# A change to a kernel

A Trainium2 kernel in raw Bass. Each change is traced through the code before it is run; then its result is given, and at the end why.

## The inputs

From the reference program:

~~~python
kernel_name = 'mk_conv_preact_d1_conv_nchw128_r4_14a504'
_drawn_inputs = setup_inputs
def setup_inputs(seed: int=0):
    np.random.seed(seed)
    _w = jnp.asarray
    def _rec_inputs():
        import jax
        import jax.numpy as jnp
        _gk = jax.random.key(seed)
        x = -0.0003957 + 1 * jax.random.normal(jax.random.fold_in(_gk, 1), (32, 32, 56, 56), jnp.float32)
        return x
    x = _rec_inputs()
    def _L0_conv_setup():
        import jax, jax.numpy as jnp
        import numpy as np
        DILATED_KS = (7, 7)
        SCALING = 1.0
        GROUPS = 1
        STRIDE = (1, 1)
        PADDING = (3, 3)
        def construct_kernel(weight, P):
            Hk, Wk = DILATED_KS
            lim_h, lim_w = (Hk // 2, Wk // 2)
            O, Cg, K = weight.shape
            ph = jnp.clip(P[0] * SCALING, -lim_h, lim_h) + lim_h
            pw = jnp.clip(P[1] * SCALING, -lim_w, lim_w) + lim_w
            ih = jnp.floor(ph).astype(jnp.int32)
            iw = jnp.floor(pw).astype(jnp.int32)
            rh = ph - ih
            rw = pw - iw
            cidx = jnp.broadcast_to(jnp.arange(Cg)[:, None], (Cg, K))
            kern = jnp.zeros((O, Cg, Hk, Wk), dtype=weight.dtype)
            corners = [(0, 0, (1 - rh) * (1 - rw)), (0, 1, (1 - rh) * rw), (1, 0, rh * (1 - rw)), (1, 1, rh * rw)]
            for di, dj, frac in corners:
                kern = kern.at[:, cidx, ih + di, iw + dj].add(weight * frac[None], mode='drop')
            return kern
        key = jax.random.key(seed)
        k1, k2, k3, k4 = jax.random.split(key, 4)
        x = jax.random.normal(k1, (32, 32, 56, 56), dtype=jnp.float32)
        weight = jax.random.normal(k2, (32, 32, 9), dtype=jnp.float32) * 0.05
        P = jax.random.normal(k3, (2, 32, 9), dtype=jnp.float32)
        bias = jax.random.normal(k4, (32,), dtype=jnp.float32) * 0.05
        return {'x': x, 'weight': weight, 'P': P, 'bias': bias}
    _L0_conv_all = _L0_conv_setup()
    _L0_conv_in = {k: v for k, v in _L0_conv_all.items() if k in ('weight', 'P', 'bias')}
    del _L0_conv_all
    return {'x': x, 'L0_conv_weight': _L0_conv_in['weight'], 'L0_conv_P': _L0_conv_in['P'], 'L0_conv_bias': _L0_conv_in['bias']}
def setup_inputs(seed=0):
    import zlib
    import numpy as np
    out = dict(_drawn_inputs(seed))
    spreads = {}
    factors = {}
    for name, (base, spread) in spreads.items():
        noise = np.random.default_rng([zlib.crc32(name.encode()), seed]).standard_normal(out[name].shape)
        drawn = base * np.exp(spread * noise) if base else spread * noise
        out[name] = jnp.asarray(drawn.astype(out[name].dtype))
    for name, factor in factors.items():
        out[name] = (out[name] * factor).astype(out[name].dtype)
    return out
~~~

## The kernel

This version passes the check below.

~~~python
import concourse.bass as bass
from concourse import mybir
from contextlib import ExitStack
BATCH, CH, SIDE = 32, 32, 56
TAPS = 7
POINTS = 9
GROUPS = 4
ROWS = SIDE // GROUPS
PER = 2
UNITS = BATCH // PER
LINES = PER * ROWS
PLANE = ROWS * SIDE
PAD = TAPS // 2
WPAD = 64
QW = SIDE // 4
QS = QW + 1
QP = 16
N = LINES * QW
V = 12
VO = V * CH
X_SCALE = 256.0
W_SCALE = 2048.0
EPS = 1e-5
RING = 4
BANKS = 6
STREAMS = [(1, 0), (1, 1), (1, 2), (0, 0), (0, 1), (0, 2), (2, 0), (2, 1), (2, 2)]
NS = len(STREAMS)
SUMMED = {(1, 0): 1, (1, 2): 2, (1, 1): 3, (0, 1): 4, (2, 1): 5}
STEP_OF = [3, 2, 4, 6, 5, 7, 9, 8, 10]
PREP = 10
NEWTON = 5
DMA = 16
LOAD = PER * GROUPS * DMA
def build(nc, x, weight, P, bias, out):
    fp32 = mybir.dt.float32
    fp16 = mybir.dt.float16
    i32 = mybir.dt.int32
    ALU = mybir.AluOpType
    ACT = mybir.ActivationFunctionType
    AX = mybir.AxisListType
    ctx = ExitStack()
    with ctx:
        def sb(name, shape, dt):
            return ctx.enter_context(nc.sbuf_tensor(name, shape, dt))
        def sem(name):
            return ctx.enter_context(nc.semaphore(name))
        xraw = sb("xraw", [128, RING * PER, PLANE], fp32)
        junk = sb("junk", [128, 2, PER, PLANE], fp16)
        xn = sb("xn", [128, LINES, WPAD], fp32)
        d = sb("d", [128, 2, LINES, WPAD // 2], fp32)
        e = sb("e", [128, 3, 2, LINES, QP], fp32)
        xhi = sb("xhi", [128, 2, NS, PER, ROWS, QP], fp16)
        xlo = sb("xlo", [128, 2, NS, PER, ROWS, QP], fp16)
        late = sb("late", [128, 9 * N + PER * PLANE], fp32)
        middle = late[:, 0:3 * N].rearrange("p (j n) -> p j n", j=3)
        pair = late[:, 3 * N:9 * N].rearrange("p (j n) -> p j n", j=6)
        part = late[:, 9 * N:9 * N + 4 * N].rearrange("p (k n) -> p k n", k=4)
        prod = late[:, 0:2 * TAPS * CH * POINTS].rearrange("p (a o k) -> p a o k", o=CH, k=POINTS)
        result = sb("result", [128, 2, PER * PLANE], fp32)
        fold = sb("fold", [128, 128], fp32)
        xsum = sb("xsum", [128, PER], fp32)
        negmean = sb("negmean", [128, PER], fp32)
        ssq = sb("ssq", [128, PER], fp32)
        var = sb("var", [128, PER], fp32)
        std = sb("std", [128, PER], fp32)
        rinv = sb("rinv", [128, PER], fp32)
        rtmp = sb("rtmp", [128, PER], fp32)
        scale = sb("scale", [128, PER], fp32)
        ident = sb("ident", [128, 128], fp32)
        ones = sb("ones", [1, 128], fp32)
        pts = sb("pts", [128, 2, POINTS], fp32)
        wnat = sb("wnat", [CH, GROUPS, CH * POINTS], fp32)
        coloff = sb("coloff", [128, 2], fp32)
        hath = sb("hath", [128, TAPS, POINTS], fp32)
        hatw = sb("hatw", [128, 2, POINTS], fp32)
        hat2 = sb("hat2", [128, 2, TAPS, POINTS], fp32)
        kern = sb("kern", [128, 2, TAPS * CH], fp32)
        filt = sb("filt", [128, 3, 4, VO], fp32)
        filtsum = result[:, :, :].rearrange("p a n -> p (a n)")[:, 0:6 * VO].rearrange(
            "p (i q v) -> p i q v", i=3, q=2)
        whi = sb("whi", [128, 3, 3, 2, VO], fp16)
        wlo = sb("wlo", [128, 3, 3, 2, VO], fp16)
        wmax = sb("wmax", [CH, 1], fp32)
        srow = sb("srow", [1, 4], fp32)
        unused = sb("unused", [1, 1], fp32)
        scales = sb("scales", [128, 2], fp32)
        biascol = sb("biascol", [128, 1], fp32)
        banks = [ctx.enter_context(nc.psum_tensor(f"bank{k}", [128, 512], fp32)) for k in range(BANKS)]
        mean_ps = ctx.enter_context(nc.psum_tensor("mean_ps", [128, 512], fp32))
        var_ps = ctx.enter_context(nc.psum_tensor("var_ps", [128, 512], fp32))
        x_loaded = [sem("x_loaded_even"), sem("x_loaded_odd")]
        stored = [sem("stored_even"), sem("stored_odd")]
        points_loaded = sem("points_loaded")
        weights_loaded = sem("weights_loaded")
        weights_turned = sem("weights_turned")
        bias_loaded = sem("bias_loaded")
        spread_by_sync = sem("spread_by_sync")
        spread_by_pool = sem("spread_by_pool")
        sum_ready = sem("sum_ready")
        mean_in_psum = sem("mean_in_psum")
        negmean_ready = sem("negmean_ready")
        ssq_ready = sem("ssq_ready")
        var_in_psum = sem("var_in_psum")
        var_ready = sem("var_ready")
        std_ready = sem("std_ready")
        newton = sem("newton")
        prepared = sem("prepared")
        hi_ready = sem("hi_ready")
        lo_ready = sem("lo_ready")
        conv_done = sem("conv_done")
        middle_ready = sem("middle_ready")
        pair_ready = sem("pair_ready")
        image_added = sem("image_added")
        final_added = sem("final_added")
        fold_built = sem("fold_built")
        ident_built = sem("ident_built")
        ones_built = sem("ones_built")
        coloff_built = sem("coloff_built")
        filt_zeroed = sem("filt_zeroed")
        xn_zeroed = sem("xn_zeroed")
        hats = sem("hats")
        wmax_ready = sem("wmax_ready")
        wmax_row = sem("wmax_row")
        srow_step = sem("srow_step")
        scales_in_psum = sem("scales_in_psum")
        scales_ready = sem("scales_ready")
        kern_ready = sem("kern_ready")
        filt_summed = sem("filt_summed")
        whi_ready = sem("whi_ready")
        wlo_ready = sem("wlo_ready")
        block = ctx.enter_context(nc.Block())
        def image(r, m):
            return xraw[:, r * PER + m, :]
        def dram_rows(t, u, m, g):
            return t[bass.ds(u * PER + m, 1), :, g::GROUPS, :].rearrange("m c n w -> (m c) n w")
        def stream(s):
            i, j = STREAMS[s]
            if j != 1:
                return e[:, i, j // 2, :, 0:width(s)]
            if i == 1:
                return xn[:, :, 3:4 * width(s):4]
            return d[:, i // 2, :, 1:2 * width(s):2]
        def width(s):
            return QS - 1 if STREAMS[s] in ((1, 1), (1, 2), (2, 1), (2, 2)) else QS
        def split(t, par, s):
            return t[:, par, s, :, :, 0:width(s)]
        def as_images(ap):
            return ap.rearrange("p (m n) w -> p m n w", m=PER)
        def filter_of(i, j):
            return filtsum[:, i, :, :] if j == 1 else filt[:, i, j // 2::2, :]
        def spread(queue, pieces, done):
            queue.wait_ge(filt_zeroed, 1)
            queue.wait_ge(kern_ready, 1)
            for g, q in pieces:
                queue.dma_start(filt[32 * g:32 * g + 32, 0:3:2, q, (g + 1) * CH:(g + 1 + TAPS) * CH],
                                kern[32 * q:32 * q + 32, :, :]).then_inc(done, DMA)
        pieces = [(g, q) for g in range(GROUPS) for q in range(GROUPS)]
        by_pool = 6
        @block.sync
        def _(sp):
            def load(u, r):
                for m in range(PER):
                    for g in range(GROUPS):
                        sp.dma_start(image(r, m)[32 * g:32 * g + 32, :].rearrange("c (n w) -> c n w", w=SIDE),
                                     dram_rows(x, u, m, g)).then_inc(x_loaded[r % 2], DMA)
            def store(u, par):
                for m in range(PER):
                    for g in range(GROUPS):
                        sp.dma_start(dram_rows(out, u, m, g),
                                     result[32 * g:32 * g + 32, par, PLANE * m:PLANE * (m + 1)].rearrange(
                                         "c (n w) -> c n w", w=SIDE)).then_inc(stored[par], DMA)
            load(0, 0)
            load(1, 1)
            spread(sp, pieces[by_pool:], spread_by_sync)
            sp.wait_ge(sum_ready, 1)
            load(2, 2)
            sp.wait_ge(sum_ready, 2)
            load(3, 3)
            with sp.Fori(0, UNITS // RING - 1) as it:
                for h in range(RING):
                    u = it * RING + h
                    sp.wait_ge(final_added, 4 * u + 8)
                    store(u, h % 2)
                    sp.wait_ge(sum_ready, u + 3)
                    load(u + RING, h)
            for u in range(UNITS - RING, UNITS):
                sp.wait_ge(final_added, 4 * u + 8)
                store(u, u % 2)
            for par in range(2):
                sp.wait_ge(stored[par], LOAD * (UNITS // 2))
        @block.scalar
        def _(act):
            act.dma_start(wnat[:, :, :], weight.rearrange("o (a c) k -> o a (c k)", a=1)
                          .broadcast_to([CH, GROUPS, CH * POINTS])).then_inc(weights_loaded, DMA)
            for t in range(2):
                act.dma_start(pts[:, t, :], P[t:t + 1, :, :].broadcast_to([GROUPS, CH, POINTS])
                              ).then_inc(points_loaded, DMA)
            act.dma_start(biascol[:, :], bias.rearrange("(a c b) -> a c b", a=1, b=1)
                          .broadcast_to([GROUPS, CH, 1])).then_inc(bias_loaded, DMA)
            act.wait_ge(ones_built, 1)
            act.activation(unused[:, :], ones[:, 0:1], ACT.Sqrt)
            def sums(u, r, nth):
                act.wait_ge(x_loaded[r % 2], LOAD * (nth + 1))
                act.wait_ge(mean_in_psum, u)
                for m in range(PER):
                    last = act.activation(junk[:, r % 2, m, :], image(r, m), ACT.Identity, accum_out=xsum[:, m:m + 1])
                last.then_inc(sum_ready, 1)
            def squares(u, r):
                act.wait_ge(negmean_ready, u + 1)
                for m in range(PER):
                    last = act.activation(junk[:, r % 2, m, :], image(r, m), ACT.Square, bias=negmean[:, m:m + 1],
                                          accum_out=ssq[:, m:m + 1])
                last.then_inc(ssq_ready, 1)
            def root(u):
                act.wait_ge(var_ready, u + 1)
                act.activation(std[:, :], var[:, :], ACT.Sqrt).then_inc(std_ready, 1)
            def high(u, par, s):
                act.wait_ge(prepared, PREP * u + STEP_OF[s])
                act.activation(split(xhi, par, s), as_images(stream(s)), ACT.Copy).then_inc(hi_ready, 1)
            def step(u, h, nth, streams, stats):
                def mid(j):
                    act.wait_ge(conv_done, NS * u + j + 1)
                    act.wait_ge(pair_ready, 6 * u + 4 + j)
                    act.activation(middle[:, j, :], banks[(NS * h + j) % BANKS][:, 0:N], ACT.Identity,
                                   bias=biascol[:, 0:1] if j == 1 else 0.0,
                                   scale=scales[:, 1:2]).then_inc(middle_ready, 1)
                if stats:
                    sums(u + 2, (h + 2) % RING, nth)
                for j in range(3):
                    mid(j)
                    if streams:
                        for s in range(3 * j, 3 * j + 3):
                            high(u + 1, 1 - h % 2, s)
                if stats:
                    squares(u + 2, (h + 2) % RING)
                    root(u + 2)
            sums(0, 0, 0)
            sums(1, 1, 0)
            squares(0, 0)
            root(0)
            for s in range(NS):
                high(0, 0, s)
                if s == 3:
                    squares(1, 1)
            act.wait_ge(scales_ready, 1)
            act.wait_ge(spread_by_sync, (GROUPS * GROUPS - by_pool) * DMA)
            act.wait_ge(spread_by_pool, by_pool * DMA)
            for n, (i, j) in enumerate(STREAMS):
                if n == 5:
                    root(1)
                if (i, j) in SUMMED:
                    act.wait_ge(filt_summed, SUMMED[i, j])
                act.activation(whi[:, i, j, :, :], filter_of(i, j), ACT.Copy, scale=scales[:, 0:1]
                               ).then_inc(whi_ready, 1)
            act.wait_ge(bias_loaded, DMA)
            with act.Fori(0, UNITS // RING - 1) as it:
                for h in range(RING):
                    step(it * RING + h, h, it * (RING // 2) + (h // 2 + 1), True, True)
            for h in range(RING):
                u = UNITS - RING + h
                step(u, h, u // 2 + 1, u + 1 < UNITS, u + 2 < UNITS)
        @block.vector
        def _(dve):
            def mean(u):
                dve.wait_ge(mean_in_psum, u + 1)
                dve.tensor_copy(negmean[:, :], mean_ps[:, 0:PER]).then_inc(negmean_ready, 1)
            def rstd(u):
                dve.wait_ge(var_in_psum, u + 1)
                dve.tensor_scalar(var[:, :], var_ps[:, 0:PER], -1.0, EPS, ALU.mult, ALU.add).then_inc(var_ready, 1)
                dve.wait_ge(std_ready, u + 1)
                k = NEWTON * u
                dve.reciprocal(rinv[:, :], std[:, :]).then_inc(newton, 1)
                dve.wait_ge(newton, k + 1)
                dve.tensor_tensor(rtmp[:, :], rinv[:, :], rinv[:, :], ALU.mult).then_inc(newton, 1)
                dve.wait_ge(newton, k + 2)
                dve.tensor_tensor(rtmp[:, :], rtmp[:, :], var[:, :], ALU.mult).then_inc(newton, 1)
                dve.wait_ge(newton, k + 3)
                dve.tensor_scalar(rtmp[:, :], rtmp[:, :], -0.5 * X_SCALE, 1.5 * X_SCALE,
                                  ALU.mult, ALU.add).then_inc(newton, 1)
                dve.wait_ge(newton, k + 4)
                dve.tensor_tensor(scale[:, :], rtmp[:, :], rinv[:, :], ALU.mult).then_inc(newton, 1)
            def normalise(u, r):
                dve.wait_ge(newton, NEWTON * (u + 1))
                if not isinstance(u, int) or u > 0:
                    dve.wait_ge(hi_ready, NS * u)
                    dve.wait_ge(lo_ready, NS * u)
                for m in range(PER):
                    dve.tensor_scalar(xn[:, ROWS * m:ROWS * m + ROWS, PAD:PAD + SIDE],
                                      image(r, m).rearrange("p (n w) -> p n w", w=SIDE),
                                      negmean[:, m:m + 1], scale[:, m:m + 1],
                                      ALU.add, ALU.mult).then_inc(prepared, 1)
            def differences(u, steps):
                def less(step, o, a, b, need):
                    if step in steps:
                        if need:
                            dve.wait_ge(prepared, PREP * u + need)
                        dve.tensor_tensor(o, a, b, ALU.subtract).then_inc(prepared, 1)
                half = 2 * QS + 1
                d0, d1 = d[:, 0, :, :], d[:, 1, :, :]
                less(3, e[:, 1, 0, :, 0:QS], xn[:, :, 1:4 * QS + 1:4], xn[:, :, 3:4 * QS:4], 2)
                less(4, e[:, 1, 1, :, 0:QS], xn[:, :, 5:4 * QS + 2:4], xn[:, :, 3:4 * QS:4], 0)
                less(5, d0[:, :, 0:half], xn[:, :, 0:2 * half:2], xn[:, :, 1:2 * half:2], 0)
                less(6, e[:, 0, 0, :, 0:QS], d0[:, :, 0:2 * QS:2], d0[:, :, 1:2 * QS:2], 5)
                less(7, e[:, 0, 1, :, 0:QS], d0[:, :, 2:2 * QS + 1:2], d0[:, :, 1:2 * QS:2], 0)
                less(8, d1[:, :, 0:half], xn[:, :, 2:2 * half + 1:2], xn[:, :, 1:2 * half:2], 0)
                less(9, e[:, 2, 0, :, 0:QS], d1[:, :, 0:2 * QS:2], d1[:, :, 1:2 * QS:2], 8)
                less(10, e[:, 2, 1, :, 0:QS], d1[:, :, 2:2 * QS + 1:2], d1[:, :, 1:2 * QS:2], 0)
            def low(u, par, s):
                dve.wait_ge(hi_ready, NS * u + s + 1)
                dve.tensor_tensor(split(xlo, par, s), as_images(stream(s)), split(xhi, par, s),
                                  ALU.subtract).then_inc(lo_ready, 1)
            def pairs(u, h, s):
                dve.wait_ge(conv_done, NS * u + s + 1)
                if s == 3:
                    dve.wait_ge(final_added, 4 * u + 4)
                dve.wait_ge(middle_ready, 3 * u + s % 3 + 1)
                dve.scalar_tensor_tensor(pair[:, s - 3, :], banks[(NS * h + s) % BANKS][:, 0:N], scales[:, 1:2],
                                         middle[:, s % 3, :], ALU.mult, ALU.add).then_inc(pair_ready, 1)
            def step(u, h, streams, stats):
                if streams:
                    normalise(u + 1, (h + 1) % RING)
                    differences(u + 1, range(3, PREP + 1))
                    for s in range(NS):
                        low(u + 1, 1 - h % 2, s)
                if stats:
                    mean(u + 2)
                for s in range(3, 6):
                    pairs(u, h, s)
                if stats:
                    rstd(u + 2)
                for s in range(6, NS):
                    pairs(u, h, s)
            for g in range(GROUPS):
                for a in range(2):
                    dve.memset(coloff[32 * g:32 * g + 32, a:a + 1], -2.0 * g - a).then_inc(coloff_built, 1)
            dve.memset(ones[:, :], 1.0).then_inc(ones_built, 1)
            dve.memset(xn[:, :, 0:PAD], 0.0).then_inc(xn_zeroed, 1)
            dve.memset(xn[:, :, PAD + SIDE:WPAD], 0.0).then_inc(xn_zeroed, 1)
            dve.wait_ge(points_loaded, 2 * DMA)
            dve.tensor_scalar(pts[:, :, :], pts[:, :, :], -float(PAD), float(PAD), ALU.max, ALU.min).then_inc(hats, 1)
            dve.wait_ge(hats, 1)
            dve.wait_ge(coloff_built, 2 * GROUPS)
            for r in range(TAPS):
                dve.tensor_scalar(hath[:, r, :], pts[:, 0, :], float(PAD), -float(TAPS - 1 - r),
                                  ALU.add, ALU.add).then_inc(hats, 1)
            for a in range(2):
                dve.tensor_scalar(hatw[:, a, :], pts[:, 1, :], float(PAD), coloff[:, a:a + 1],
                                  ALU.add, ALU.add).then_inc(hats, 1)
            k = 1 + TAPS + 2
            dve.wait_ge(hats, k)
            for t in (hath, hatw):
                dve.scalar_tensor_tensor(t[:, :, :], t[:, :, :], -1.0, t[:, :, :], ALU.mult, ALU.min).then_inc(hats, 1)
            dve.wait_ge(hats, k + 2)
            for t in (hath, hatw):
                dve.tensor_scalar(t[:, :, :], t[:, :, :], 1.0, 0.0, ALU.add, ALU.max).then_inc(hats, 1)
            dve.wait_ge(hats, k + 4)
            for a in range(2):
                dve.tensor_tensor(hat2[:, a, :, :], hath[:, :, :],
                                  hatw[:, a:a + 1, :].broadcast_to([128, TAPS, POINTS]), ALU.mult).then_inc(hats, 1)
            dve.wait_ge(weights_loaded, DMA)
            dve.tensor_reduce(wmax[:, :], wnat[:, 0, :], AX.X, ALU.max, apply_absolute_value=True
                              ).then_inc(wmax_ready, 1)
            dve.wait_ge(wmax_row, 1)
            dve.tensor_reduce(srow[:, 0:1], banks[1][0:1, 0:CH], AX.X, ALU.max).then_inc(srow_step, 1)
            dve.wait_ge(srow_step, 1)
            dve.tensor_scalar(srow[:, 1:2], srow[:, 0:1], 2.0 ** -80, None, ALU.max).then_inc(srow_step, 1)
            dve.wait_ge(srow_step, 2)
            dve.tensor_scalar(srow[:, 0:1].bitcast(i32), srow[:, 1:2].bitcast(i32), 0x7F800000, None,
                              ALU.bitwise_and).then_inc(srow_step, 1)
            dve.wait_ge(srow_step, 3)
            dve.reciprocal(srow[:, 1:2], srow[:, 0:1]).then_inc(srow_step, 1)
            dve.wait_ge(srow_step, 4)
            dve.tensor_scalar(srow[:, 2:3], srow[:, 1:2], W_SCALE, None, ALU.mult).then_inc(srow_step, 1)
            dve.tensor_scalar(srow[:, 3:4], srow[:, 0:1], 1.0 / (W_SCALE * X_SCALE), None,
                              ALU.mult).then_inc(srow_step, 1)
            dve.wait_ge(hats, k + 6)
            dve.wait_ge(weights_turned, 1)
            flat = hat2[:, :, :, :].rearrange("p a r k -> p (a r) k")
            turned = banks[0][:, 0:POINTS * CH].rearrange("p (k o) -> p o k", o=CH)
            dve.tensor_tensor(prod, flat.unsqueeze(2).broadcast_to([128, 2 * TAPS, CH, POINTS]),
                              turned.unsqueeze(1).broadcast_to([128, 2 * TAPS, CH, POINTS]),
                              ALU.mult).then_inc(hats, 1)
            mean(0)
            dve.wait_ge(hats, k + 7)
            dve.tensor_reduce(kern[:, :, :].rearrange("p a (r o) -> p (a r) o", o=CH), prod, AX.X, ALU.add
                              ).then_inc(kern_ready, 1)
            dve.wait_ge(scales_in_psum, 1)
            dve.tensor_copy(scales[:, :], banks[2][:, 0:2]).then_inc(scales_ready, 1)
            rstd(0)
            dve.wait_ge(xn_zeroed, 2)
            normalise(0, 0)
            differences(0, (3, 4))
            mean(1)
            differences(0, range(5, PREP + 1))
            low(0, 0, 0)
            dve.wait_ge(spread_by_sync, (GROUPS * GROUPS - by_pool) * DMA)
            dve.wait_ge(spread_by_pool, by_pool * DMA)
            for m in range(2):
                dve.tensor_tensor(filt[:, 1, m::2, :], filt[:, 0, m::2, :], filt[:, 2, m::2, :], ALU.add
                                  ).then_inc(filt_summed, 1)
            def low_filter(n):
                i, j = STREAMS[n]
                dve.wait_ge(whi_ready, n + 1)
                dve.scalar_tensor_tensor(wlo[:, i, j, :, :], filter_of(i, j), scales[:, 0:1], whi[:, i, j, :, :],
                                         ALU.mult, ALU.subtract).then_inc(wlo_ready, 1)
            def sum_filters(i, before):
                dve.wait_ge(filt_summed, before)
                dve.tensor_tensor(filtsum[:, i, :, :], filt[:, i, 0::2, :], filt[:, i, 1::2, :], ALU.add
                                  ).then_inc(filt_summed, 1)
            low_filter(0)
            sum_filters(1, 2)
            for n in range(1, NS):
                if n == 3:
                    sum_filters(0, 2)
                if n == 5:
                    rstd(1)
                if n == 6:
                    sum_filters(2, 2)
                low(0, 0, n)
                low_filter(n)
            with dve.Fori(0, UNITS // RING - 1) as it:
                for h in range(RING):
                    step(it * RING + h, h, True, True)
            for h in range(RING):
                u = UNITS - RING + h
                step(u, h, u + 1 < UNITS, u + 2 < UNITS)
        @block.gpsimd
        def _(pool):
            pool.memset(ident[:, :], 0.0).then_inc(ident_built, 1)
            pool.memset(fold[:, :], 0.0).then_inc(fold_built, 1)
            pool.wait_ge(ident_built, 1)
            pool.affine_select(out=ident[:, :], in_=ident[:, :], compare_op=ALU.not_equal, fill=1.0,
                               base=0, pattern=[[-1, 128]], channel_multiplier=1).then_inc(ident_built, 1)
            for n, k in enumerate(range(1 - GROUPS, GROUPS)):
                pool.wait_ge(fold_built, n + 1)
                pool.affine_select(out=fold[:, :], in_=fold[:, :], compare_op=ALU.not_equal,
                                   fill=-1.0 / (SIDE * SIDE), base=32 * k, pattern=[[-1, 128]],
                                   channel_multiplier=1).then_inc(fold_built, 1)
            pool.memset(filt[:, :, :, :], 0.0).then_inc(filt_zeroed, 1)
            def step(u, h, before, first=False):
                def cols(t, k):
                    return t.rearrange("p (l q k) -> p l q k", q=QW, k=4)[:, :, :, k]
                def lines(ap):
                    return ap.rearrange("p (l q) -> p l q", q=QW)
                photo = xraw[:, PER * h:PER * (h + 1), :].rearrange("p m n -> p (m n)")
                if h >= 2 or not first:
                    pool.wait_ge(stored[h % 2], LOAD * before)
                for k in range(4):
                    a, b = divmod(k, 2)
                    pool.wait_ge(pair_ready, 6 * u + 6 + 3 * a + b + 1)
                    pool.wait_ge(final_added, 4 * u + k + 1)
                    pool.tensor_tensor(lines(part[:, k, :]), lines(pair[:, 3 * a + b, :]), cols(photo, 2 * b + a),
                                       ALU.add).then_inc(image_added, 1)
                    pool.wait_ge(image_added, 4 * u + k + 1)
                    pool.wait_ge(pair_ready, 6 * u + 6 + 3 * a + b + 2)
                    pool.tensor_tensor(cols(result[:, h % 2, :], 2 * b + a), lines(part[:, k, :]),
                                       lines(pair[:, 3 * a + b + 1, :]), ALU.add).then_inc(final_added, 1)
            spread(pool, pieces[:by_pool], spread_by_pool)
            pool.memset(part[:, 3, N - 1:N], 0.0).then_inc(pair_ready, 6)
            pool.memset(part[:, 3, N - 2:N - 1], 0.0).then_inc(final_added, 4)
            for h in range(RING):
                step(h, h, h // 2, True)
            with pool.Fori(1, UNITS // RING) as it:
                for h in range(RING):
                    step(it * RING + h, h, it * (RING // 2) + h // 2)
        @block.tensor
        def _(pe):
            pe.wait_ge(weights_loaded, DMA)
            pe.wait_ge(ident_built, 2)
            by_point = wnat[:, :, :].rearrange("o g (c k) -> o k (g c)", k=POINTS)
            for k in range(POINTS):
                last = pe.matmul(banks[0][:, k * CH:(k + 1) * CH],
                                 by_point[:, k, :],
                                 ident[0:CH, 0:CH], start=True, stop=True)
            last.then_inc(weights_turned, 1)
            pe.wait_ge(wmax_ready, 1)
            pe.matmul(banks[1][0:1, 0:CH], wmax[:, :], ident[0:CH, 0:CH], start=True, stop=True).then_inc(wmax_row, 1)
            pe.wait_ge(srow_step, 6)
            pe.wait_ge(ones_built, 1)
            pe.matmul(banks[2][:, 0:2], ones[:, :], srow[:, 2:4], start=True, stop=True).then_inc(scales_in_psum, 1)
            pe.wait_ge(fold_built, 2 * GROUPS)
            def mean(u):
                pe.wait_ge(sum_ready, u + 1)
                pe.wait_ge(negmean_ready, u)
                pe.matmul(mean_ps[:, 0:PER], fold[:, :], xsum[:, :], start=True, stop=True).then_inc(mean_in_psum, 1)
            def variance(u):
                pe.wait_ge(ssq_ready, u + 1)
                pe.wait_ge(var_ready, u)
                pe.matmul(var_ps[:, 0:PER], fold[:, :], ssq[:, :], start=True, stop=True).then_inc(var_in_psum, 1)
            def convolve(u, h, s):
                i, j = STREAMS[s]
                pe.wait_ge(wlo_ready, s + 1)
                pe.wait_ge(lo_ready, NS * u + s + 1)
                if s < BANKS:
                    pe.wait_ge(pair_ready, 6 * u + s + 1)
                else:
                    pe.wait_ge(middle_ready, 3 * u + s - BANKS + 1)
                into = banks[(NS * h + s) % BANKS][:, 0:N].rearrange("p (m n q) -> p m n q", m=PER, q=QW)
                order = [(q, t, n) for q in range(1 if (i, j) == (2, 2) else 2) for t in (0, -1, 1) for n in range(3)]
                order = order[:2] + order[3:] + order[2:3]
                for c, (q, t, n) in enumerate(order):
                    v = (1 - t) * GROUPS * CH
                    top, end = max(0, -t), ROWS - max(0, t)
                    wide = min(QW, width(s) - q)
                    w, xs = ((whi, xhi), (whi, xlo), (wlo, xhi))[n]
                    last = pe.matmul(into[:, :, top:end, 0:wide], w[:, i, j, q, v:v + 128],
                                     xs[:, h, s, :, top + t:end + t, q:q + wide],
                                     start=c == 0, stop=c == len(order) - 1)
                last.then_inc(conv_done, 1)
            def step(u, h, stats):
                for s in range(NS):
                    if stats and s == 3:
                        mean(u + 2)
                    if stats and s == 6:
                        variance(u + 2)
                    convolve(u, h, s)
            mean(0)
            variance(0)
            mean(1)
            variance(1)
            with pe.Fori(0, UNITS // 2 - 1) as it:
                for h in range(2):
                    step(it * 2 + h, h, True)
            step(UNITS - 2, 0, False)
            step(UNITS - 1, 1, False)
def kernel(**inputs):
    import numpy as np
    import concourse.bacc as bacc
    from concourse.bass_utils import run_bass_kernel_spmd
    nc = bacc.Bacc("TRN2", target_bir_lowering=False, num_devices=1)
    arrays, args = {}, []
    for name in ("x", "L0_conv_weight", "L0_conv_P", "L0_conv_bias"):
        a = np.ascontiguousarray(inputs[name])
        arrays[name] = a
        args.append(nc.dram_tensor(name, a.shape, mybir.dt.from_np(a.dtype), kind="ExternalInput").ap())
    args.append(nc.dram_tensor("out", (BATCH, CH, SIDE, SIDE), mybir.dt.float32, kind="ExternalOutput").ap())
    build(nc, *args)
    r = run_bass_kernel_spmd(nc, [arrays], core_ids=[0])
    return r.results[0]["out"]
~~~

## The check

Each version is built for the chip and then run in the instruction-level simulator with its race detector on. The run must end, and the outputs must be finite and agree with the reference within bounds. A version can fail by a data race, a semaphore race, a deadlock, NaN or inf, wrong values, a read of memory that it has not written, or a refusal by the build. The simulator fills memory that was never written with NaN and refuses most reads of bytes that still belong to an earlier tile.

## Change 1, to the kernel above

~~~diff
--- before.py
+++ after.py
@@ -25,7 +25,7 @@
 BANKS = 6
 STREAMS = [(1, 0), (1, 1), (1, 2), (0, 0), (0, 1), (0, 2), (2, 0), (2, 1), (2, 2)]
 NS = len(STREAMS)
-SUMMED = {(1, 0): 1, (1, 2): 2, (1, 1): 3, (0, 1): 4, (2, 1): 5}
+BY_DVE = 4
 STEP_OF = [3, 2, 4, 6, 5, 7, 9, 8, 10]
 PREP = 10
 NEWTON = 5
@@ -71,6 +71,7 @@
         pts = sb("pts", [128, 2, POINTS], fp32)
         wnat = sb("wnat", [CH, GROUPS, CH * POINTS], fp32)
         coloff = sb("coloff", [128, 2], fp32)
+        wts = sb("wts", [128, POINTS, CH], fp32)
         hath = sb("hath", [128, TAPS, POINTS], fp32)
         hatw = sb("hatw", [128, 2, POINTS], fp32)
         hat2 = sb("hat2", [128, 2, TAPS, POINTS], fp32)
@@ -93,6 +94,7 @@
         points_loaded = sem("points_loaded")
         weights_loaded = sem("weights_loaded")
         weights_turned = sem("weights_turned")
+        weights_copied = sem("weights_copied")
         bias_loaded = sem("bias_loaded")
         spread_by_sync = sem("spread_by_sync")
         spread_by_pool = sem("spread_by_pool")
@@ -111,6 +113,7 @@
         middle_ready = sem("middle_ready")
         pair_ready = sem("pair_ready")
         image_added = sem("image_added")
+        last_image_added = sem("last_image_added")
         final_added = sem("final_added")
         fold_built = sem("fold_built")
         ident_built = sem("ident_built")
@@ -127,7 +130,11 @@
         kern_ready = sem("kern_ready")
         filt_summed = sem("filt_summed")
         whi_ready = sem("whi_ready")
-        wlo_ready = sem("wlo_ready")
+        wlo_by_dve = sem("wlo_by_dve")
+        wlo_by_pool = sem("wlo_by_pool")
+        filt_summed_by_pool = sem("filt_summed_by_pool")
+        products_by_pool = sem("products_by_pool")
+        last_added = sem("last_added")
         block = ctx.enter_context(nc.Block())
         def image(r, m):
             return xraw[:, r * PER + m, :]
@@ -149,13 +156,35 @@
         def filter_of(i, j):
             return filtsum[:, i, :, :] if j == 1 else filt[:, i, j // 2::2, :]
         def spread(queue, pieces, done):
-            queue.wait_ge(filt_zeroed, 1)
+            queue.wait_ge(filt_zeroed, 2)
             queue.wait_ge(kern_ready, 1)
             for g, q in pieces:
                 queue.dma_start(filt[32 * g:32 * g + 32, 0:3:2, q, (g + 1) * CH:(g + 1 + TAPS) * CH],
                                 kern[32 * q:32 * q + 32, :, :]).then_inc(done, DMA)
         pieces = [(g, q) for g in range(GROUPS) for q in range(GROUPS)]
         by_pool = 6
+        def cols(t, k):
+            return t.rearrange("p (l q k) -> p l q k", q=QW, k=4)[:, :, :, k]
+        def lines(ap):
+            return ap.rearrange("p (l q) -> p l q", q=QW)
+        def add_image(eng, h, k):
+            photo = xraw[:, PER * h:PER * (h + 1), :].rearrange("p m n -> p (m n)")
+            return eng.tensor_tensor(lines(part[:, k, :]), lines(pair[:, 3 * (k // 2) + k % 2, :]),
+                                     cols(photo, 2 * (k % 2) + k // 2), ALU.add)
+        def add_pair(eng, h, k):
+            return eng.tensor_tensor(cols(result[:, h % 2, :], 2 * (k % 2) + k // 2), lines(part[:, k, :]),
+                                     lines(pair[:, 3 * (k // 2) + k % 2 + 1, :]), ALU.add)
+        def products(eng, a):
+            return eng.tensor_tensor(prod[:, TAPS * a:TAPS * (a + 1), :, :],
+                                     hat2[:, a, :, :].unsqueeze(2).broadcast_to([128, TAPS, CH, POINTS]),
+                                     wts[:, :, :].rearrange("p k o -> p o k").unsqueeze(1).broadcast_to(
+                                         [128, TAPS, CH, POINTS]), ALU.mult)
+        def sum_filters(eng, i):
+            return eng.tensor_tensor(filtsum[:, i, :, :], filt[:, i, 0::2, :], filt[:, i, 1::2, :], ALU.add)
+        def low_filter(eng, n):
+            i, j = STREAMS[n]
+            eng.wait_ge(whi_ready, n + 1)
+            return eng.tensor_tensor(wlo[:, i, j, :, :], filter_of(i, j), whi[:, i, j, :, :], ALU.subtract)
         @block.sync
         def _(sp):
             def load(u, r):
@@ -163,14 +192,23 @@
                     for g in range(GROUPS):
                         sp.dma_start(image(r, m)[32 * g:32 * g + 32, :].rearrange("c (n w) -> c n w", w=SIDE),
                                      dram_rows(x, u, m, g)).then_inc(x_loaded[r % 2], DMA)
+            def finished(u):
+                sp.wait_ge(last_added, u + 1)
             def store(u, par):
                 for m in range(PER):
                     for g in range(GROUPS):
                         sp.dma_start(dram_rows(out, u, m, g),
                                      result[32 * g:32 * g + 32, par, PLANE * m:PLANE * (m + 1)].rearrange(
                                          "c (n w) -> c n w", w=SIDE)).then_inc(stored[par], DMA)
+            sp.dma_start(wnat[:, :, :], weight.rearrange("o (a c) k -> o a (c k)", a=1)
+                          .broadcast_to([CH, GROUPS, CH * POINTS])).then_inc(weights_loaded, DMA)
+            for t in range(2):
+                sp.dma_start(pts[:, t, :], P[t:t + 1, :, :].broadcast_to([GROUPS, CH, POINTS])
+                              ).then_inc(points_loaded, DMA)
             load(0, 0)
             load(1, 1)
+            sp.dma_start(biascol[:, :], bias.rearrange("(a c b) -> a c b", a=1, b=1)
+                          .broadcast_to([GROUPS, CH, 1])).then_inc(bias_loaded, DMA)
             spread(sp, pieces[by_pool:], spread_by_sync)
             sp.wait_ge(sum_ready, 1)
             load(2, 2)
@@ -179,24 +217,17 @@
             with sp.Fori(0, UNITS // RING - 1) as it:
                 for h in range(RING):
                     u = it * RING + h
-                    sp.wait_ge(final_added, 4 * u + 8)
+                    finished(u)
                     store(u, h % 2)
                     sp.wait_ge(sum_ready, u + 3)
                     load(u + RING, h)
             for u in range(UNITS - RING, UNITS):
-                sp.wait_ge(final_added, 4 * u + 8)
+                finished(u)
                 store(u, u % 2)
             for par in range(2):
                 sp.wait_ge(stored[par], LOAD * (UNITS // 2))
         @block.scalar
         def _(act):
-            act.dma_start(wnat[:, :, :], weight.rearrange("o (a c) k -> o a (c k)", a=1)
-                          .broadcast_to([CH, GROUPS, CH * POINTS])).then_inc(weights_loaded, DMA)
-            for t in range(2):
-                act.dma_start(pts[:, t, :], P[t:t + 1, :, :].broadcast_to([GROUPS, CH, POINTS])
-                              ).then_inc(points_loaded, DMA)
-            act.dma_start(biascol[:, :], bias.rearrange("(a c b) -> a c b", a=1, b=1)
-                          .broadcast_to([GROUPS, CH, 1])).then_inc(bias_loaded, DMA)
             act.wait_ge(ones_built, 1)
             act.activation(unused[:, :], ones[:, 0:1], ACT.Sqrt)
             def sums(u, r, nth):
@@ -217,15 +248,13 @@
             def high(u, par, s):
                 act.wait_ge(prepared, PREP * u + STEP_OF[s])
                 act.activation(split(xhi, par, s), as_images(stream(s)), ACT.Copy).then_inc(hi_ready, 1)
-            def step(u, h, nth, streams, stats):
+            def step(u, h, nth, streams, stats, early):
                 def mid(j):
                     act.wait_ge(conv_done, NS * u + j + 1)
                     act.wait_ge(pair_ready, 6 * u + 4 + j)
                     act.activation(middle[:, j, :], banks[(NS * h + j) % BANKS][:, 0:N], ACT.Identity,
                                    bias=biascol[:, 0:1] if j == 1 else 0.0,
                                    scale=scales[:, 1:2]).then_inc(middle_ready, 1)
-                if stats:
-                    sums(u + 2, (h + 2) % RING, nth)
                 for j in range(3):
                     mid(j)
                     if streams:
@@ -234,31 +263,37 @@
                 if stats:
                     squares(u + 2, (h + 2) % RING)
                     root(u + 2)
+                if early:
+                    sums(u + 3, (h + 3) % RING, nth)
+            act.wait_ge(weights_turned, 1)
+            act.activation(wts[:, :, :], banks[0][:, 0:POINTS * CH].rearrange("p (k o) -> p k o", o=CH), ACT.Copy
+                           ).then_inc(weights_copied, 1)
             sums(0, 0, 0)
-            sums(1, 1, 0)
             squares(0, 0)
             root(0)
+            sums(1, 1, 0)
             for s in range(NS):
                 high(0, 0, s)
                 if s == 3:
                     squares(1, 1)
-            act.wait_ge(scales_ready, 1)
             act.wait_ge(spread_by_sync, (GROUPS * GROUPS - by_pool) * DMA)
             act.wait_ge(spread_by_pool, by_pool * DMA)
             for n, (i, j) in enumerate(STREAMS):
-                if n == 5:
+                if n == 4:
                     root(1)
-                if (i, j) in SUMMED:
-                    act.wait_ge(filt_summed, SUMMED[i, j])
-                act.activation(whi[:, i, j, :, :], filter_of(i, j), ACT.Copy, scale=scales[:, 0:1]
-                               ).then_inc(whi_ready, 1)
+                    sums(2, 2, 1)
+                if i == 1:
+                    act.wait_ge(filt_summed, {0: 1, 2: 2, 1: 3}[j])
+                elif j == 1:
+                    act.wait_ge(filt_summed_by_pool, {0: 1, 2: 2}[i])
+                act.activation(whi[:, i, j, :, :], filter_of(i, j), ACT.Copy).then_inc(whi_ready, 1)
             act.wait_ge(bias_loaded, DMA)
             with act.Fori(0, UNITS // RING - 1) as it:
                 for h in range(RING):
-                    step(it * RING + h, h, it * (RING // 2) + (h // 2 + 1), True, True)
+                    step(it * RING + h, h, it * (RING // 2) + (h + 3) // 2, True, True, True)
             for h in range(RING):
                 u = UNITS - RING + h
-                step(u, h, u // 2 + 1, u + 1 < UNITS, u + 2 < UNITS)
+                step(u, h, (u + 3) // 2, u + 1 < UNITS, u + 2 < UNITS, u + 3 < UNITS)
         @block.vector
         def _(dve):
             def mean(u):
@@ -312,11 +347,22 @@
             def pairs(u, h, s):
                 dve.wait_ge(conv_done, NS * u + s + 1)
                 if s == 3:
-                    dve.wait_ge(final_added, 4 * u + 4)
+                    dve.wait_ge(final_added, 3 * u + 3)
+                if s == 7 and (not isinstance(u, int) or u > 0):
+                    dve.wait_ge(last_added, u)
                 dve.wait_ge(middle_ready, 3 * u + s % 3 + 1)
                 dve.scalar_tensor_tensor(pair[:, s - 3, :], banks[(NS * h + s) % BANKS][:, 0:N], scales[:, 1:2],
                                          middle[:, s % 3, :], ALU.mult, ALU.add).then_inc(pair_ready, 1)
-            def step(u, h, streams, stats):
+            def last_phase(u, h, before, first):
+                dve.wait_ge(pair_ready, 6 * u + 6 + 5)
+                add_image(dve, h, 3).then_inc(last_image_added, 1)
+                dve.wait_ge(last_image_added, u + 1)
+                dve.wait_ge(pair_ready, 6 * u + 6 + 6)
+                if h >= 2 or not first:
+                    dve.wait_ge(stored[h % 2], LOAD * before)
+                dve.wait_ge(final_added, 3 * u + 6)
+                add_pair(dve, h, 3).then_inc(last_added, 1)
+            def step(u, h, before, streams, stats, first=False):
                 if streams:
                     normalise(u + 1, (h + 1) % RING)
                     differences(u + 1, range(3, PREP + 1))
@@ -330,12 +376,17 @@
                     rstd(u + 2)
                 for s in range(6, NS):
                     pairs(u, h, s)
+                last_phase(u, h, before, first)
             for g in range(GROUPS):
                 for a in range(2):
                     dve.memset(coloff[32 * g:32 * g + 32, a:a + 1], -2.0 * g - a).then_inc(coloff_built, 1)
             dve.memset(ones[:, :], 1.0).then_inc(ones_built, 1)
             dve.memset(xn[:, :, 0:PAD], 0.0).then_inc(xn_zeroed, 1)
             dve.memset(xn[:, :, PAD + SIDE:WPAD], 0.0).then_inc(xn_zeroed, 1)
+            dve.memset(filt[:, 0, :, :], 0.0).then_inc(filt_zeroed, 1)
+            dve.wait_ge(weights_loaded, DMA)
+            dve.tensor_reduce(wmax[:, :], wnat[:, 0, :], AX.X, ALU.max, apply_absolute_value=True
+                              ).then_inc(wmax_ready, 1)
             dve.wait_ge(points_loaded, 2 * DMA)
             dve.tensor_scalar(pts[:, :, :], pts[:, :, :], -float(PAD), float(PAD), ALU.max, ALU.min).then_inc(hats, 1)
             dve.wait_ge(hats, 1)
@@ -357,9 +408,9 @@
             for a in range(2):
                 dve.tensor_tensor(hat2[:, a, :, :], hath[:, :, :],
                                   hatw[:, a:a + 1, :].broadcast_to([128, TAPS, POINTS]), ALU.mult).then_inc(hats, 1)
-            dve.wait_ge(weights_loaded, DMA)
-            dve.tensor_reduce(wmax[:, :], wnat[:, 0, :], AX.X, ALU.max, apply_absolute_value=True
-                              ).then_inc(wmax_ready, 1)
+            dve.wait_ge(hats, k + 6)
+            dve.wait_ge(weights_copied, 1)
+            products(dve, 0).then_inc(hats, 1)
             dve.wait_ge(wmax_row, 1)
             dve.tensor_reduce(srow[:, 0:1], banks[1][0:1, 0:CH], AX.X, ALU.max).then_inc(srow_step, 1)
             dve.wait_ge(srow_step, 1)
@@ -373,57 +424,48 @@
             dve.tensor_scalar(srow[:, 2:3], srow[:, 1:2], W_SCALE, None, ALU.mult).then_inc(srow_step, 1)
             dve.tensor_scalar(srow[:, 3:4], srow[:, 0:1], 1.0 / (W_SCALE * X_SCALE), None,
                               ALU.mult).then_inc(srow_step, 1)
-            dve.wait_ge(hats, k + 6)
-            dve.wait_ge(weights_turned, 1)
-            flat = hat2[:, :, :, :].rearrange("p a r k -> p (a r) k")
-            turned = banks[0][:, 0:POINTS * CH].rearrange("p (k o) -> p o k", o=CH)
-            dve.tensor_tensor(prod, flat.unsqueeze(2).broadcast_to([128, 2 * TAPS, CH, POINTS]),
-                              turned.unsqueeze(1).broadcast_to([128, 2 * TAPS, CH, POINTS]),
-                              ALU.mult).then_inc(hats, 1)
-            mean(0)
             dve.wait_ge(hats, k + 7)
-            dve.tensor_reduce(kern[:, :, :].rearrange("p a (r o) -> p (a r) o", o=CH), prod, AX.X, ALU.add
-                              ).then_inc(kern_ready, 1)
+            for a in range(2):
+                if a:
+                    mean(0)
+                    dve.wait_ge(products_by_pool, 1)
+                dve.tensor_reduce(kern[:, a, :].rearrange("p (r o) -> p r o", o=CH),
+                                  prod[:, TAPS * a:TAPS * (a + 1), :, :], AX.X, ALU.add).then_inc(hats, 1)
             dve.wait_ge(scales_in_psum, 1)
             dve.tensor_copy(scales[:, :], banks[2][:, 0:2]).then_inc(scales_ready, 1)
+            dve.wait_ge(scales_ready, 1)
+            dve.wait_ge(hats, k + 9)
+            dve.tensor_scalar(kern[:, :, :], kern[:, :, :], scales[:, 0:1], None, ALU.mult).then_inc(kern_ready, 1)
             rstd(0)
             dve.wait_ge(xn_zeroed, 2)
             normalise(0, 0)
             differences(0, (3, 4))
             mean(1)
             differences(0, range(5, PREP + 1))
-            low(0, 0, 0)
             dve.wait_ge(spread_by_sync, (GROUPS * GROUPS - by_pool) * DMA)
             dve.wait_ge(spread_by_pool, by_pool * DMA)
             for m in range(2):
                 dve.tensor_tensor(filt[:, 1, m::2, :], filt[:, 0, m::2, :], filt[:, 2, m::2, :], ALU.add
                                   ).then_inc(filt_summed, 1)
-            def low_filter(n):
-                i, j = STREAMS[n]
-                dve.wait_ge(whi_ready, n + 1)
-                dve.scalar_tensor_tensor(wlo[:, i, j, :, :], filter_of(i, j), scales[:, 0:1], whi[:, i, j, :, :],
-                                         ALU.mult, ALU.subtract).then_inc(wlo_ready, 1)
-            def sum_filters(i, before):
-                dve.wait_ge(filt_summed, before)
-                dve.tensor_tensor(filtsum[:, i, :, :], filt[:, i, 0::2, :], filt[:, i, 1::2, :], ALU.add
-                                  ).then_inc(filt_summed, 1)
-            low_filter(0)
-            sum_filters(1, 2)
+                if m == 0:
+                    low(0, 0, 0)
+            low_filter(dve, 0).then_inc(wlo_by_dve, 1)
+            dve.wait_ge(filt_summed, 2)
+            sum_filters(dve, 1).then_inc(filt_summed, 1)
             for n in range(1, NS):
+                low(0, 0, n)
+                if n < BY_DVE:
+                    low_filter(dve, n).then_inc(wlo_by_dve, 1)
                 if n == 3:
-                    sum_filters(0, 2)
-                if n == 5:
                     rstd(1)
-                if n == 6:
-                    sum_filters(2, 2)
-                low(0, 0, n)
-                low_filter(n)
-            with dve.Fori(0, UNITS // RING - 1) as it:
+            for h in range(RING):
+                step(h, h, h // 2, True, True, True)
+            with dve.Fori(1, UNITS // RING - 1) as it:
                 for h in range(RING):
-                    step(it * RING + h, h, True, True)
+                    step(it * RING + h, h, it * (RING // 2) + h // 2, True, True)
             for h in range(RING):
                 u = UNITS - RING + h
-                step(u, h, u + 1 < UNITS, u + 2 < UNITS)
+                step(u, h, u // 2, u + 1 < UNITS, u + 2 < UNITS)
         @block.gpsimd
         def _(pool):
             pool.memset(ident[:, :], 0.0).then_inc(ident_built, 1)
@@ -436,28 +478,30 @@
                 pool.affine_select(out=fold[:, :], in_=fold[:, :], compare_op=ALU.not_equal,
                                    fill=-1.0 / (SIDE * SIDE), base=32 * k, pattern=[[-1, 128]],
                                    channel_multiplier=1).then_inc(fold_built, 1)
-            pool.memset(filt[:, :, :, :], 0.0).then_inc(filt_zeroed, 1)
+            pool.memset(filt[:, 2, :, :], 0.0).then_inc(filt_zeroed, 1)
+            pool.wait_ge(hats, 1 + TAPS + 2 + 6)
+            pool.wait_ge(weights_copied, 1)
+            products(pool, 1).then_inc(products_by_pool, 1)
             def step(u, h, before, first=False):
-                def cols(t, k):
-                    return t.rearrange("p (l q k) -> p l q k", q=QW, k=4)[:, :, :, k]
-                def lines(ap):
-                    return ap.rearrange("p (l q) -> p l q", q=QW)
-                photo = xraw[:, PER * h:PER * (h + 1), :].rearrange("p m n -> p (m n)")
                 if h >= 2 or not first:
                     pool.wait_ge(stored[h % 2], LOAD * before)
-                for k in range(4):
+                for k in range(3):
                     a, b = divmod(k, 2)
                     pool.wait_ge(pair_ready, 6 * u + 6 + 3 * a + b + 1)
-                    pool.wait_ge(final_added, 4 * u + k + 1)
-                    pool.tensor_tensor(lines(part[:, k, :]), lines(pair[:, 3 * a + b, :]), cols(photo, 2 * b + a),
-                                       ALU.add).then_inc(image_added, 1)
-                    pool.wait_ge(image_added, 4 * u + k + 1)
+                    pool.wait_ge(final_added, 3 * u + k + 1)
+                    add_image(pool, h, k).then_inc(image_added, 1)
+                    pool.wait_ge(image_added, 3 * u + k + 1)
                     pool.wait_ge(pair_ready, 6 * u + 6 + 3 * a + b + 2)
-                    pool.tensor_tensor(cols(result[:, h % 2, :], 2 * b + a), lines(part[:, k, :]),
-                                       lines(pair[:, 3 * a + b + 1, :]), ALU.add).then_inc(final_added, 1)
+                    add_pair(pool, h, k).then_inc(final_added, 1)
             spread(pool, pieces[:by_pool], spread_by_pool)
-            pool.memset(part[:, 3, N - 1:N], 0.0).then_inc(pair_ready, 6)
-            pool.memset(part[:, 3, N - 2:N - 1], 0.0).then_inc(final_added, 4)
+            pool.wait_ge(spread_by_sync, (GROUPS * GROUPS - by_pool) * DMA)
+            pool.wait_ge(spread_by_pool, by_pool * DMA)
+            for i in (0, 2):
+                sum_filters(pool, i).then_inc(filt_summed_by_pool, 1)
+            for n in range(BY_DVE, NS):
+                low_filter(pool, n).then_inc(wlo_by_pool, 1)
+            pool.memset(part[:, 2, 1:2], 0.0).then_inc(pair_ready, 6)
+            pool.memset(part[:, 2, 0:1], 0.0).then_inc(final_added, 3)
             for h in range(RING):
                 step(h, h, h // 2, True)
             with pool.Fori(1, UNITS // RING) as it:
@@ -489,7 +533,10 @@
                 pe.matmul(var_ps[:, 0:PER], fold[:, :], ssq[:, :], start=True, stop=True).then_inc(var_in_psum, 1)
             def convolve(u, h, s):
                 i, j = STREAMS[s]
-                pe.wait_ge(wlo_ready, s + 1)
+                if s < BY_DVE:
+                    pe.wait_ge(wlo_by_dve, s + 1)
+                else:
+                    pe.wait_ge(wlo_by_pool, s - BY_DVE + 1)
                 pe.wait_ge(lo_ready, NS * u + s + 1)
                 if s < BANKS:
                     pe.wait_ge(pair_ready, 6 * u + s + 1)
~~~

### Trace

1. Hunks, in order.
 - `SUMMED` is replaced by `BY_DVE = 4`.
 - New buffer `wts` [128,9,32] fp32; new semaphores `weights_copied`, `last_image_added`, `last_added`, `wlo_by_dve`, `wlo_by_pool`, `filt_summed_by_pool`, `products_by_pool`.
 - `spread` waits `filt_zeroed` 2; shared helpers `add_image`, `add_pair`, `products`, `sum_filters`, `low_filter` appear.
 - Sync takes over the parameter loads, and `finished` waits `last_added`.
 - Scalar copies bank 0 to `wts`, shifts `sums` a step earlier, and drops the `scales_ready` wait.
 - Vector adds a memset of `filt[:, 0]`, half of `products`, scaling of `kern`, `last_phase`, and a peeled first ring trip.
 - GpSimd zeroes only `filt[:, 2]`, does half of `products`, two filter sums, five `wlo`, and three of four phases.
 - Tensor waits on the split `wlo` semaphores.

2. Is `filt[:, 1]`, no longer zeroed, read unwritten? `filt[:, 1, m::2, :]` for m = 0, 1 covers all four q and all 384 columns before `filt_summed` reaches 2. Scalar's stream (1,0) needs only m = 0 and waits 1; (1,1) waits 3; (1,2) waits 2. Planes 0 and 2 are zeroed by two engines, and `filt_zeroed` 2 needs both. Closed.

3. `hats`: 1 + 7 + 2 = 10 = k; then 2+2+2 gives 16 = k+6. GpSimd waits `1 + TAPS + 2 + 6` = 16, so `hat2` is complete. Vector's product gives 17, the two reductions 18 and 19, and `dve.wait_ge(hats, k + 9)` is 19. The second reduction waits `products_by_pool`. The in-place scaling also waits `scales_ready`, and `kern_ready` comes from it.

4. `wts`: Scalar reads bank 0 after `weights_turned`; both product engines wait `weights_copied`. GpSimd reads only SBUF, which matters because the Trainium skill's PSUM page bars it from PSUM. Patterns are [128,7,32,9], three free dimensions. Bank 0 is next written by stream 0, downstream of `kern_ready`. The growth of 1152 bytes sits on about 177 KB; no space concern.

5. Values: the scale is applied to `kern` instead of during `whi`. Scale is 2048 over a power of two (mantissa masked off), so sums and the fp16 split give the same results barring underflow. `low_filter` becomes filter minus `whi`, both scaled. fp32 minus fp16 into fp16 is a mix the existing `low` also uses on Vector; on GpSimd the Trainium skill does not state a bar to it.

6. Does Scalar read `scales` unordered, its wait being gone? `mid` reads `scales[:, 1:2]`, but Scalar has waited `spread_by_sync`; those DMAs follow `kern_ready`, which follows `dve.wait_ge(scales_ready, 1)`. Ordered.

7. Start-up cycle? Scalar waits `weights_turned` (Tensor, from `weights_loaded` and `ident_built`). Tensor then needs `wmax_ready`, raised early, and `srow_step` 6, after Vector's product, which needs only `weights_copied`. Then Tensor's mean(0) needs `sums(0)`; Vector's `mean(0)` proceeds. `root(0)` needs `rstd(0)`'s variance, after `kern_ready`; its inputs are `squares(0)` and variance(0). `sums(1)` waits `mean_in_psum` 1. `squares(1)` after high 3 needs Vector `mean(1)`, reached without needing those highs. No cycle.

8. Filter stage: Vector's `rstd(1)` follows `low_filter(3)`, which needs `whi_ready` 4; Scalar's `root(1)` stands at n = 4, after four `whi`. `rstd(1)` raises `var_ready` 2 and waits `std_ready` 2: matched. `sums(2, 2, 1)` needs load(2), which Sync issues after its spread and `sum_ready` 1. Stream 4 is (0,1), waiting pool sum 1; stream 7 is (2,1), waiting 2. GpSimd's `low_filter` 4..8 wait `whi_ready` 5..9, which also orders its own `filtsum` write before its read across Q7 cores. Tensor waits `wlo_by_dve` 1..4 and `wlo_by_pool` 1..5, exactly what is raised.

9. Aliases. `prod` spans 2·7·32·9 = 4032 words of `late`; `part` begins at 3528, plane 2 at 4312, plane 3 at 4704. The token memsets at 4312 and 4313 avoid `prod`. Middle, pair and part writes follow convolution, hence `kern_ready`. `filtsum` spans 2304 words of `result`. Could GpSimd's phase 0 overwrite it under a reader? Its first `add_pair` waits `pair_ready` above 6, hence unit-0 convolutions, whose `wlo` semaphores follow Vector's and Scalar's reads; GpSimd's own remaining `low_filter` calls precede the token that opens convolution. Closed.

10. Phase counts. `final_added` starts at 3 and gains 3 per unit. GpSimd at (u,k) waits 3u+k+1, which means phase k of u-1 ended; `image_added` reaches 3u+k+1. Vector at s = 3 waits 3u+3, all GpSimd phases of u-1. Pairs 4 and 5 are also read by Vector's phase 3, and s = 7 waits `last_added` u. For u = 0 nothing precedes; the peeled trip makes u an int there.

11. `last_phase` at u = 0: `pair_ready` 11 covers pair 4, 12 covers pair 5; `last_image_added` 1 orders `part[3]`. It waits `final_added` 6, all three GpSimd phases, then raises `last_added` 1. At u = 5: `pair_ready` 41 and 42, `final_added` 21, `stored[1]` LOAD·2, for stores of 1 and 3. At u = 15 `stored[1]` LOAD·7, stores 1..13. Store u itself waits `last_added` u+1, so no later DMA can meet these waits early. `Fori(1, 3)` gives units 4..11, the tail 12..15.

12. Does Sync's `last_added` cover GpSimd's photo and result accesses? Yes: `dve.wait_ge(final_added, 3 * u + 6)` stands before the increment, so reloading the ring slot and storing both planes are ordered.

13. Moved `sums(u+3)` at the end of step u: nth = (u+3)//2, giving 1 at u = 0, 3 at u = 4, 7 at u = 12. It waits `mean_in_psum` u+3, so Tensor has read the old `xsum`; that mean is at s = 3 of step u. Load(u+3) needs `last_added` u and `sum_ready` u+2, both from earlier steps. Load(u+4) waits `sum_ready` u+3, so x_loaded parity counts cannot mix with load(u+2). The `junk` half has parity of u+1, last used by `squares(u+1)`, finished before `root(u+1)` passed `var_ready`.

14. Could `last_phase` stall the ring? It waits for GpSimd on unit u, which needs only pairs already issued and old stores. Vector's next normalise comes after; Scalar's highs wait on it, but nothing in unit u does. No cycle.

15. Forecast: no fault found. The riskiest new access is Vector's write of `result` and `part[3]` in `last_phase` beside GpSimd's; `final_added` 3u+6, `stored` and `last_added` close it. A smaller residue is the builder's acceptance of the mixed-type subtraction on GpSimd. A pass is expected.

Verdict before the run: it passes the check (chance of passing: 88 in 100).

### Result

The version passed the check.

## Why change 1 passed

A near version deadlocked:

~~~text
DeadlockException: Deadlock detected!
simulate(): machine quiescent with 61 timeline(s) still parked — deadlock:
  core 0 I-1150: parked on SemWait { wait: SyncWait { sync_type: semaphore, id: 142, ant_name: Some("whi_ready"), wait_mode: sem_ge_imm, wait_value: Some(4), wait_reg: None }, receive_overhead_ns: 7 }
  core 0 I-115: parked on SemWait { wait: SyncWait { sync_type: semaphore, id: 127, ant_name: Some("final_added"), wait_mode: sem_ge_reg, wait_value: None, wait_reg: Some("SP_tmp_111") }, receive_overhead_ns: 0 }
[cut]
~~~

From that version to this one:

~~~diff
--- before.py
+++ after.py
@@ -194,5 +194,4 @@
                                      dram_rows(x, u, m, g)).then_inc(x_loaded[r % 2], DMA)
             def finished(u):
-                sp.wait_ge(final_added, 3 * u + 6)
                 sp.wait_ge(last_added, u + 1)
             def store(u, par):
@@ -281,7 +280,6 @@
             act.wait_ge(spread_by_pool, by_pool * DMA)
             for n, (i, j) in enumerate(STREAMS):
-                if n == 3:
+                if n == 4:
                     root(1)
-                if n == 4:
                     sums(2, 2, 1)
                 if i == 1:
@@ -351,4 +349,6 @@
                 if s == 3:
                     dve.wait_ge(final_added, 3 * u + 3)
+                if s == 7 and (not isinstance(u, int) or u > 0):
+                    dve.wait_ge(last_added, u)
                 dve.wait_ge(middle_ready, 3 * u + s % 3 + 1)
                 dve.scalar_tensor_tensor(pair[:, s - 3, :], banks[(NS * h + s) % BANKS][:, 0:N], scales[:, 1:2],
@@ -361,4 +361,5 @@
                 if h >= 2 or not first:
                     dve.wait_ge(stored[h % 2], LOAD * before)
+                dve.wait_ge(final_added, 3 * u + 6)
                 add_pair(dve, h, 3).then_inc(last_added, 1)
             def step(u, h, before, streams, stats, first=False):
~~~

The easiest place to break is the filter stage, where Scalar and Vector each wait on the other. Vector runs `low_filter(dve, n)` for n = 0 to 3 and only then `rstd(1)`. The n = 3 call waits `whi_ready` 4. Scalar's `root(1)` waits `var_ready` 2, which only `rstd(1)` raises. The rule, from the code: `root(1)` must follow the fourth `whi` increment. `if n == 4:` does that, because n = 0 to 3 have raised `whi_ready` to 4.

The near version had `if n == 3:`, so Scalar stopped after three `whi` activations. Vector stood at `whi_ready` 4 and never reached `rstd(1)`. The message prints that wait, I-1150 on `whi_ready` with value 4. Of all `whi_ready` waits only `low_filter(dve, 3)` has that value, since GpSimd's are 5 to 9. The parked `final_added` wait on a Sync register is likely a victim. Scalar's `var_ready` wait falls in the cut part.

In the first kernel `root(1)` at n = 5 was safe: Vector's `rstd(1)` stood before `low_filter(5)`, so it needed only `whi_ready` 5, which n = 0 to 4 had raised.

The trace in hindsight. The forecast was right, and step 8 decided it: `root(1)` at n = 4, after four `whi`, against Vector's wait for 4.

Two statements are too narrow. Step 7, "which needs only `weights_copied`": Vector's product also waits `hats` k+6, which is 16. Step 14, "needs only pairs already issued and old stores": GpSimd also waits its own `image_added` and `final_added` counts. Neither opens a cycle.

The pass settles, for this build and simulator, the mixed-type subtraction on GpSimd that step 5 and step 15 left open. A run on the chip: not run. No step rested on left-out lines.

To carry over. When two engines each run a list of steps and a handshake is moved in one list, count how many increments the other engine needs before it reaches its half, and check that the waiting side has already issued that many.
